# A change to a kernel

A Trainium2 kernel in Tile for eight cores. Each change is traced through the code before it is run; then its result is given, and at the end why.

## The inputs

From the reference program:

~~~python
kernel_name = 'mk_xattn_seq_d1_seqx_r2_80a393'
~~~

The reference program's inputs, by name, type and shape, before any split over the cores:

~~~text
x: bfloat16 [16, 512, 512]
ctx_1024: bfloat16 [16, 512, 512]
L0_xattn_Wq: bfloat16 [512, 512]
L0_xattn_bq: bfloat16 [512]
L0_xattn_Wk: bfloat16 [512, 512]
L0_xattn_bk: bfloat16 [512]
L0_xattn_Wv: bfloat16 [512, 512]
L0_xattn_bv: bfloat16 [512]
L0_xattn_Wo: bfloat16 [512, 512]
L0_xattn_bo: bfloat16 [512]
L0_xattn_ln1_g: bfloat16 [512]
L0_xattn_ln1_b: bfloat16 [512]
L0_xattn_W1: bfloat16 [512, 2048]
L0_xattn_b1: bfloat16 [2048]
L0_xattn_W2: bfloat16 [2048, 512]
L0_xattn_b2: bfloat16 [512]
L0_xattn_ln2_g: bfloat16 [512]
L0_xattn_ln2_b: bfloat16 [512]
~~~

## The kernel

This version passes the check below.

~~~python
from contextlib import ExitStack
import concourse.bass as bass
import concourse.tile as tile
from concourse import mybir
from concourse.libnrt import PhysicalAddress, get_dma_mask_from_physical, logical_to_physical_core_id
from concourse.masks import make_identity
BF = mybir.dt.bfloat16
F32 = mybir.dt.float32
I32 = mybir.dt.int32
AF = mybir.ActivationFunctionType
OP = mybir.AluOpType
ENG = mybir.EngineType
CORES = ("core_a", "core_b", "hbm")
SHIFT = 28.0
SCALE = 1.0 / (32.0 ** 0.5)
RL_LO = 1.7e-38
RL_HI = 1.6e32
VAR_HI = 1e30
ET_BUFS = 7
def input_shard_spec():
    return {"x": (CORES, None, None), "ctx_1024": (CORES, None, None)}
def kernel(tc, ins, outs):
    nc = tc.nc
    out = outs[0][:, :, :].rearrange("(r b) (n p) d -> r b n p d", b=2, p=128)
    x, cx = ins["x"], ins["ctx_1024"]
    W = {k: ins["L0_xattn_" + k] for k in
         ("Wq", "bq", "Wk", "bk", "Wv", "bv", "Wo", "bo", "ln1_g", "ln1_b", "W1", "b1", "W2", "b2", "ln2_g", "ln2_b")}
    with ExitStack() as es:
        P1 = es.enter_context(tc.sbuf_pool(name="const", bufs=1))
        PW = es.enter_context(tc.sbuf_pool(name="work", bufs=3))
        PD = es.enter_context(tc.psum_pool(name="ps_d", bufs=4))
        PS = es.enter_context(tc.psum_pool(name="ps_s", bufs=1))
        early = ExitStack()
        PX = early.enter_context(tc.sbuf_pool(name="early", bufs=1))
        ident = P1.tile([128, 128], BF, name="ident")
        make_identity(nc, ident[:])
        ctile = PX.tile([128, 4, 512], BF, name="ctile")
        cT = [PX.tile([128, 4, 512], BF, name=f"cT{b}") for b in range(2)]
        xT = [PX.tile([128, 4, 512], BF, name=f"xT{b}") for b in range(2)]
        xtile = [P1.tile([128, 4, 512], BF, name=f"xtile{b}") for b in range(2)]
        w = {k: (P1 if k == "Wo" else PX).tile([128, 4, 512], BF, name="w" + k) for k in ("Wq", "Wk", "Wv", "Wo")}
        w1 = P1.tile([128, 4, 2048], BF, name="w1")
        w2 = P1.tile([128, 16, 512], BF, name="w2")
        brow = P1.tile([32, 128], BF, name="brow")
        bc = {}
        def ld(t, src):
            nc.sync.dma_start(out=t[:], in_=src.rearrange("(n p) d -> p n d", p=128))
        def ldbc(k, eng):
            bc[k] = P1.tile([128, 512], BF, name="bc_" + k)
            eng.dma_start(out=bc[k][:], in_=W[k].rearrange("(o d) -> o d", o=1).broadcast_to([128, 512]))
        def ldT(dst, src):
            nc.sync.dma_start_transpose(out=dst[:], in_=src)
        def ldhalves(t, src):
            for i in range(2):
                nc.sync.dma_start(out=t[:, 2 * i:2 * i + 2, :],
                                  in_=src[256 * i:256 * i + 256].rearrange("(n p) d -> p n d", p=128))
        def ldcols(k):
            for i in range(2):
                nc.sync.dma_start(out=w[k][:, :, 256 * i:256 * i + 256],
                                  in_=W[k][:, 256 * i:256 * i + 256].rearrange("(n p) d -> p n d", p=128))
        ldhalves(ctile, cx[0])
        ldcols("Wk")
        for i, k in enumerate(("bk", "bq", "ln1_g", "ln1_b")):
            nc.scalar.dma_start(out=brow[4 * i:4 * i + 4, :], in_=W[k].rearrange("(t p) -> t p", p=128))
        nc.scalar.dma_start(out=brow[16:32, :], in_=W["b1"].rearrange("(t p) -> t p", p=128))
        ldT(xT[0], x[0])
        ldcols("Wq")
        ldbc("bv", nc.sync)
        ld(w["Wv"], W["Wv"])
        ldT(cT[1], cx[1])
        ldT(xT[1], x[1])
        ld(xtile[0], x[0])
        ldbc("bo", nc.sync)
        ld(w["Wo"], W["Wo"])
        ld(xtile[1], x[1])
        for k in ("ln1_g", "ln1_b", "b2"):
            ldbc(k, nc.sync)
        nc.sync.dma_start(out=w1[:], in_=W["W1"].rearrange("(n p) d -> p n d", p=128))
        zero = P1.tile([128, 512], BF, name="zero")
        nc.vector.memset(zero[:], 0.0)
        onec = P1.tile([128, 1], BF, name="onec")
        nc.vector.memset(onec[:], 1.0)
        nshift = P1.tile([128, 1], F32, name="nshift")
        nc.vector.memset(nshift[:], -SHIFT)
        nhalf = P1.tile([128, 1], F32, name="nhalf")
        nc.vector.memset(nhalf[:], -0.5)
        mask = P1.tile([128, 128], BF, name="mask")
        mask0 = P1.tile([128, 128], BF, name="mask0")
        nc.gpsimd.memset(mask[:], 1.0)
        nc.gpsimd.affine_select(out=mask[:], in_=mask[:], pattern=[[1, 128]], compare_op=OP.is_gt,
                                fill=0.0, base=0, channel_multiplier=-1)
        nc.gpsimd.tensor_copy(mask0[:], mask[:])
        nc.gpsimd.memset(mask0[0:1, 0:1], 1.0)
        bcol = P1.tile([128, 32], F32, name="bcol")
        BK, BQ, G1, B1L, BF1 = 0, 4, 8, 12, 16
        V, qT, kT, cN = [], [], [], []
        for b in range(2):
            V.append(PX.tile([128, 4, 16, 33], BF, name=f"V{b}"))
            nc.gpsimd.memset(V[b][:, :, :, 32:33], 1.0)
            qT.append(PX.tile([128, 4, 512], BF, name=f"qT{b}"))
            kT.append(PX.tile([128, 4, 512], BF, name=f"kT{b}"))
            cN.append(P1.tile([128, 4, 512], BF, name=f"cN{b}"))
        rls = P1.tile([128, 8, 16], F32, name="rls")
        mvs = P1.tile([128, 8, 2], F32, name="mvs")
        x1T = [P1.tile([128, 4, 512], BF, name=f"x1T{b}") for b in range(2)]
        x1 = [P1.tile([128, 4, 512], BF, name=f"x1_{b}") for b in range(2)]
        hT = P1.tile([128, 16, 512], BF, name="hT")
        bcb2 = P1.tile([128, 512], BF, name="bcb2")
        last = {}
        def acc(dt=F32):
            return PD.tile([128, 512], dt, name="d")
        def transpose_one(dst, src, n, on_act=False):
            p = acc(BF)
            for t in range(4):
                nc.tensor.transpose(p[:, 128 * t:128 * t + 128], src[:, n, 128 * t:128 * t + 128], ident[:])
            o, i = dst[:, :, 128 * n:128 * n + 128], p[:].rearrange("p (t q) -> p t q", t=4)
            if on_act:
                nc.scalar.copy(o, i)
            else:
                nc.vector.tensor_copy(o, i)
        def proj(dst, wt, src, m, bias, on_act=False, cols=slice(0, 512)):
            p = acc()
            for t in range(4):
                nc.tensor.matmul(p[:, cols], lhsT=wt[:, t, 128 * m:128 * m + 128], rhs=src[:, t, cols],
                                 start=(t == 0), stop=(t == 3))
            if on_act:
                nc.scalar.activation(dst[:, m, cols], p[:, cols], AF.Identity, bias=bcol[:, bias + m:bias + m + 1])
            else:
                nc.vector.tensor_scalar(out=dst[:, m, cols], in0=p[:, cols], scalar1=bcol[:, bias + m:bias + m + 1],
                                        scalar2=None, op0=OP.add)
        def vproj(b, cT, n):
            p = acc()
            for t in range(4):
                nc.tensor.matmul(p[:], lhsT=cT[:, t, 128 * n:128 * n + 128], rhs=w["Wv"][:, t, :],
                                 start=(t == 0), stop=(t == 3))
            nc.vector.tensor_tensor(out=V[b][:, n, :, 0:32], in0=p[:].rearrange("p (h d) -> p h d", d=32),
                                    in1=bc["bv"][:].rearrange("p (h d) -> p h d", d=32), op=OP.add)
        ets = {}
        def score_step(b, items):
            ps = PS.tile([128, 4, 512], F32, name="s")
            e = PX.tile([128, 4, 512], BF, name="et", bufs=ET_BUFS)
            N = 0
            diag = []
            for g, kb, k in items:
                q0 = max(128 * kb, 256 * k)
                w_ = 256 * k + 256 - q0
                for j in range(4):
                    r = 32 * j
                    nc.tensor.matmul(ps[:, j, N:N + w_], lhsT=kT[b][r:r + 32, g, 128 * kb:128 * kb + 128],
                                     rhs=qT[b][r:r + 32, g, q0:q0 + w_], start=True, stop=True)
                if kb >= 2 * k:
                    diag.append((kb, e[:, :, N:N + 128]))
                ets[b, g, kb, k] = (e, N - q0)
                N += w_
            nc.scalar.activation(e[:, :, 0:N], ps[:, :, 0:N], AF.Exp, bias=nshift[:], scale=SCALE)
            def masks():
                for i, (kb, d) in enumerate(diag):
                    mk = mask0 if kb == 0 else mask
                    eng = nc.gpsimd if i == len(diag) - 1 else nc.vector
                    eng.tensor_tensor(out=d, in0=d, in1=mk[:].unsqueeze(1).broadcast_to([128, 4, 128]), op=OP.mult)
            return masks
        def av_half(b, g, k):
            pc = PD.tile([128, 512], F32, name="d")
            for q in range(2):
                qb = 2 * k + q
                for h in range(4):
                    o = pc[:, 132 * q + 33 * h:132 * q + 33 * h + 33]
                    seq = [x for x in (2, 3, 1, 0) if x <= qb]
                    for i, kb in enumerate(seq):
                        e, off = ets[b, g, kb, k]
                        off += 128 * qb
                        nc.tensor.matmul(o, lhsT=e[:, h, off:off + 128], rhs=V[b][:, kb, 4 * g + h, :],
                                         start=(i == 0), stop=(i == len(seq) - 1))
            pv = pc[:, 0:264].rearrange("p (s e) -> p s e", e=33)
            rl = rls[:, 4 * b + g, 8 * k:8 * k + 8]
            nc.vector.reciprocal(rl, pv[:, :, 32])
            nc.vector.tensor_tensor(out=cN[b][:, 2 * k:2 * k + 2, 128 * g:128 * g + 128].rearrange("p q (h d) -> p q h d", d=32),
                                    in0=pv[:, :, 0:32].rearrange("p (q h) d -> p q h d", h=4),
                                    in1=rl.rearrange("p (q h) -> p q h", h=4).unsqueeze(3).broadcast_to([128, 2, 4, 32]),
                                    op=OP.mult)
            if g == 3 and k == 0:
                nc.vector.memset(cN[b][0:1, 0, :], 0.0)
        def safe_attention(b):
            for h in range(16):
                g, r = h // 4, 32 * (h % 4)
                for qb in range(4):
                    nk = 128 * qb + 128
                    ps = PD.tile([128, 512], F32, name="d")
                    nc.tensor.matmul(ps[:, 0:nk], lhsT=qT[b][r:r + 32, g, 128 * qb:128 * qb + 128],
                                     rhs=kT[b][r:r + 32, g, 0:nk], start=True, stop=True)
                    sc = PW.tile([128, 512], F32, name="s1", bufs=4)
                    nc.vector.tensor_copy(sc[:, 0:nk], ps[:, 0:nk])
                    diag = sc[:, 128 * qb:nk]
                    if qb == 0:
                        nc.gpsimd.affine_select(out=diag[:, 1:128], in_=diag[:, 1:128], pattern=[[-1, 127]], compare_op=OP.is_gt,
                                                fill=-1e30, base=-1, channel_multiplier=1)
                    else:
                        nc.gpsimd.affine_select(out=diag, in_=diag, pattern=[[-1, 128]], compare_op=OP.is_gt,
                                                fill=-1e30, base=0, channel_multiplier=1)
                    m = PW.tile([128, 1], F32, name="fm")
                    nc.vector.reduce_max(m[:], sc[:, 0:nk], axis=mybir.AxisListType.X)
                    nc.vector.tensor_scalar(out=m[:], in0=m[:], scalar1=-SCALE, scalar2=None, op0=OP.mult)
                    e = PW.tile([128, 512], BF, name="fe", bufs=2)
                    nc.scalar.activation(e[:, 0:nk], sc[:, 0:nk], AF.Exp, bias=m[:], scale=SCALE)
                    pt = PD.tile([128, 512], BF, name="d")
                    for k in range(qb + 1):
                        nc.tensor.transpose(pt[:, 128 * k:128 * k + 128], e[:, 128 * k:128 * k + 128], ident[:])
                    eT = PW.tile([128, 512], BF, name="y")
                    nc.vector.tensor_copy(eT[:, 0:nk], pt[:, 0:nk])
                    pc = PD.tile([128, 512], F32, name="d")
                    for k in range(qb + 1):
                        nc.tensor.matmul(pc[:, 0:33], lhsT=eT[:, 128 * k:128 * k + 128], rhs=V[b][:, k, h, :],
                                         start=(k == 0), stop=(k == qb))
                    fr = PW.tile([128, 1], F32, name="fr")
                    nc.vector.reciprocal(fr[:], pc[:, 32:33])
                    nc.vector.tensor_scalar(out=cN[b][:, qb, 32 * h:32 * h + 32], in0=pc[:, 0:32],
                                            scalar1=fr[:], scalar2=None, op0=OP.mult)
            nc.vector.memset(cN[b][0:1, 0, :], 0.0)
        def rstd(mv):
            rs = PW.tile([128, 1], F32, name="rs", bufs=5)
            nc.vector.tensor_scalar(out=rs[:], in0=mv[:, 1:2], scalar1=1e-5, scalar2=None, op0=OP.add)
            last[ENG.Pool] = nc.gpsimd.tensor_tensor(out=rs[:], in0=rs[:], in1=nhalf[:], op=OP.pow)
            return rs
        ctxT = [P1.tile([128, 4, 512], BF, name="ctxT")] * 2
        def o_proj(b, n):
            p = acc()
            for t in range(4):
                last[ENG.PE] = nc.tensor.matmul(p[:], lhsT=ctxT[b][:, t, 128 * n:128 * n + 128], rhs=w["Wo"][:, t, :],
                                 start=(t == 0), stop=(t == 3))
            s = PW.tile([128, 512], F32, name="s1", bufs=4)
            nc.vector.tensor_tensor(out=s[:], in0=p[:], in1=xtile[b][:, n, :], op=OP.add)
            st = PW.tile([128, 6], F32, name="st", bufs=4)
            nc.vector.bn_stats(st[:], s[:])
            mv = mvs[:, 4 * b + n, :]
            last[ENG.DVE] = nc.vector.bn_aggr(mv, st[:])
            rs = rstd(mv)
            def norm():
                nc.vector.tensor_scalar(out=cN[b][:, n, :], in0=s[:], scalar1=mv[:, 0:1], scalar2=rs[:],
                                        op0=OP.subtract, op1=OP.mult)
            return norm
        def x_norm(b, n):
            xn = cN[b][:, n, :]
            pt = acc(BF)
            for t in range(4):
                nc.tensor.transpose(pt[:, 128 * t:128 * t + 128], xn[:, 128 * t:128 * t + 128], ident[:])
            for t in range(4):
                o, i = x1T[b][:, t, 128 * n:128 * n + 128], pt[:, 128 * t:128 * t + 128]
                if t % 2 and b == 1:
                    nc.scalar.activation(o, i, AF.Identity, bias=bcol[:, B1L + t:B1L + t + 1], scale=bcol[:, G1 + t:G1 + t + 1])
                else:
                    nc.vector.tensor_scalar(out=o, in0=i, scalar1=bcol[:, G1 + t:G1 + t + 1],
                                            scalar2=bcol[:, B1L + t:B1L + t + 1], op0=OP.mult, op1=OP.add)
        def x1_op(b, n):
            xn = cN[b][:, n, :]
            nc.gpsimd.tensor_tensor(out=x1[b][:, n, :], in0=xn, in1=bc["ln1_g"][:], op=OP.mult)
            nc.gpsimd.tensor_tensor(out=x1[b][:, n, :], in0=x1[b][:, n, :], in1=bcb2[:], op=OP.add)
        def out_proj(b):
            for n in range(4):
                transpose_one(ctxT[b], cN[b], n)
            for n in range(4):
                o_proj(b, n)()
            for n in range(4):
                x_norm(b, n)
            if b == 0:
                for n in range(4):
                    x1_op(b, n)
        def ffn1(b, m, lo=0, hi=512, on_act=True):
            p = acc()
            for t in range(4):
                nc.tensor.matmul(p[:, 0:hi - lo], lhsT=w1[:, t, 128 * m:128 * m + 128], rhs=x1T[b][:, t, lo:hi],
                                 start=(t == 0), stop=(t == 3))
            if on_act:
                last[ENG.Activation] = nc.scalar.activation(hT[:, m, lo:hi], p[:, 0:hi - lo], AF.Relu,
                                                            bias=bcol[:, BF1 + m:BF1 + m + 1])
            else:
                nc.vector.tensor_scalar(out=hT[:, m, lo:hi], in0=p[:, 0:hi - lo], scalar1=bcol[:, BF1 + m:BF1 + m + 1],
                                        scalar2=0.0, op0=OP.add, op1=OP.max)
        yos = {(0, n): P1.tile([128, 512], BF, name=f"yo0{n}") for n in range(4)}
        def ffn2_mm(p, n, lo=0, hi=16):
            for m in range(lo, hi):
                nc.tensor.matmul(p, lhsT=hT[:, m, 128 * n:128 * n + 128], rhs=w2[:, m, :],
                                 start=(m == 0), stop=(m == 15))
        def ffn2_ln(b, n, p):
            s = PW.tile([128, 512], F32, name="s1", bufs=4)
            nc.vector.tensor_tensor(out=s[:], in0=p, in1=x1[b][:, n, :], op=OP.add)
            st = PW.tile([128, 6], F32, name="st", bufs=4)
            nc.vector.bn_stats(st[:], s[:])
            mv = PW.tile([128, 2], F32, name="mv")
            nc.vector.bn_aggr(mv[:], st[:])
            rs = rstd(mv)
            y = PW.tile([128, 512], F32, name="y2")
            nc.vector.scalar_tensor_tensor(out=y[:], in0=s[:], scalar=mv[:, 0:1], in1=bc["ln2_g"][:],
                                           op0=OP.subtract, op1=OP.mult)
            nc.vector.scalar_tensor_tensor(out=yos[b, n][:], in0=y[:], scalar=rs[:], in1=bc["ln2_b"][:],
                                           op0=OP.mult, op1=OP.add)
        def T0(dst, src, n, a=False):
            return lambda: transpose_one(dst, src, n, a)
        def XB(b, n):
            return lambda: nc.gpsimd.tensor_tensor(out=xtile[b][:, n, :], in0=xtile[b][:, n, :], in1=bc["bo"][:], op=OP.add)
        def K(b, m, a=False):
            return lambda: proj(kT[b], w["Wk"], cT[b], m, BK, a)
        def Q(b, m, a=False):
            return lambda: proj(qT[b], w["Wq"], xT[b], m, BQ, a)
        def Qh(b, m, k, a=False):
            return lambda: proj(qT[b], w["Wq"], xT[b], m, BQ, a, slice(256 * k, 256 * k + 256))
        def Vp(b, n):
            return lambda: vproj(b, cT[b], n)
        def AV(b, g, k):
            return lambda: av_half(b, g, k)
        def DT(b, n):
            return lambda: nc.sync.dma_start_transpose(out=ctxT[b][:, :, 128 * n:128 * n + 128], in_=cN[b][:, n, :])
        def DX(b, n):
            return lambda: nc.sync.dma_start_transpose(out=x1T[b][:, :, 128 * n:128 * n + 128], in_=cN[b][:, n, :])
        def XS(b, k):
            def f():
                for t in range(4):
                    o = x1T[b][:, t, 256 * k:256 * k + 256]
                    nc.vector.tensor_scalar(out=o, in0=o, scalar1=bcol[:, G1 + t:G1 + t + 1],
                                            scalar2=bcol[:, B1L + t:B1L + t + 1], op0=OP.mult, op1=OP.add)
            return f
        def O(b, n):
            def f():
                norms[b, n] = o_proj(b, n)
            return f
        norms = {}
        def XN(b, n):
            return lambda: norms[b, n]()
        def X1(n):
            return lambda: x1_op(0, n)
        def F(h, lo, hi, both=True):
            def f():
                for m in range(lo, hi):
                    ffn1(0, m, 256 * h, 256 * h + 256, not both or m % 2 == 1)
            return f
        def BB():
            nc.gpsimd.tensor_tensor(out=bcb2[:], in0=bc["ln1_b"][:], in1=bc["b2"][:], op=OP.add)
        def W2(i):
            return lambda: nc.sync.dma_start(out=w2[:, 4 * i:4 * i + 4, :],
                                             in_=W["W2"][512 * i:512 * i + 512].rearrange("(n p) d -> p n d", p=128))
        def LD2(k):
            return lambda: ldbc(k, nc.sync)
        slots = [
            [Q(0, 1), Vp(0, 0)], [Q(0, 2), Vp(0, 1)], [Q(0, 3), AV(0, 0, 0), Vp(0, 2)], [Vp(0, 3), AV(0, 1, 0), Qh(0, 0, 1), K(1, 0), XB(0, 0)],
            [AV(0, 2, 0), K(1, 1), AV(0, 3, 0), DT(0, 0), DT(0, 1), Qh(1, 0, 0), XB(0, 1)], [K(1, 2), Q(1, 1)],
            [K(1, 3), Q(1, 2)], [O(0, 0), O(0, 1), XN(0, 0), DX(0, 0)], [Q(1, 3), XN(0, 1), DX(0, 1), Vp(1, 0)],
            [Vp(1, 1), AV(0, 0, 1), Qh(1, 0, 1), XB(0, 2), W2(0), W2(1)], [Vp(1, 2), Vp(1, 3), XB(0, 3), XS(0, 0), W2(2), W2(3)],
            [AV(0, 1, 1), F(0, 0, 3)], [AV(0, 2, 1), AV(0, 3, 1), DT(0, 2), DT(0, 3), F(0, 3, 4), LD2("ln2_g"), LD2("ln2_b")],
            [F(0, 4, 7), AV(1, 0, 0), AV(1, 1, 0)], [O(0, 2), AV(1, 2, 0), AV(1, 3, 0), DT(1, 0), DT(1, 1), F(0, 7, 8), XB(1, 0)],
            [O(0, 3), XN(0, 2), DX(0, 2), F(0, 8, 10), XB(1, 1)],
            [F(0, 10, 12), XN(0, 3), DX(0, 3), F(0, 12, 14)], [O(1, 0), F(0, 14, 16)],
            [XS(0, 1), AV(1, 0, 1), O(1, 1), F(1, 0, 1)], [XN(1, 0), DX(1, 0), F(1, 1, 5)],
            [XN(1, 1), DX(1, 1), AV(1, 1, 1), F(1, 5, 8)],
        ]
        kv0, kv1 = [(0, 0), (1, 0)], [(2, 1), (3, 1)]
        def pack(p, q):
            return [[(0, *p), (0, *q), (1, *q)], [(1, *p), (2, *p)], [(2, *q), (3, *p), (3, *q)]]
        full = [[(g, 0, 1), (g, 1, 1)] for g in range(4)]
        h0, h1 = pack(*kv0), pack(*kv1)
        tail = [full[0], full[1], h1[0], full[2], h1[1], full[3], h1[2]]
        steps = [(0, it) for it in [[(g, *kv0[0]), (g, *kv0[1])] for g in range(4)] + tail] + [(1, it) for it in h0 + tail]
        with tc.manual_schedule(engines={ENG.PE, ENG.Pool, ENG.DVE, ENG.SP}):
            pw = PS.tile([128, 4, 512], F32, name="s")
            for _ in range(8):
                nc.tensor.matmul(pw[:, 0, :], lhsT=zero[:, 0:128], rhs=zero[:], start=True, stop=True)
            for n in range(4):
                T0(cT[0], ctile, n, n % 2 == 1)()
            pb = PD.tile([128, 512], BF, name="d")
            nc.tensor.transpose(pb[:, 0:32], brow[:], ident[0:32, 0:32])
            nc.vector.tensor_copy(bcol[:], pb[:, 0:32])
            for k in range(2):
                proj(kT[0], w["Wk"], cT[0], 0, BK, True, slice(256 * k, 256 * k + 256))
            K(0, 1, True)()
            K(0, 2)()
            Qh(0, 0, 0, True)()
            K(0, 3)()
            masks = lambda: None
            for i, fill in enumerate(slots):
                now = score_step(*steps[i])
                masks()
                masks = now
                for f in fill:
                    f()
            masks()
            F(1, 8, 10, False)()
            AV(1, 2, 1)()
            F(1, 10, 11, False)()
            AV(1, 3, 1)()
            DT(1, 2)()
            DT(1, 3)()
            XS(1, 0)()
            XB(1, 2)()
            XB(1, 3)()
            BB()
            c1 = P1.tile([128, 128], F32, name="c1")
            nc.vector.tensor_scalar(out=c1[:], in0=rls[:].rearrange("p a b -> p (a b)"), scalar1=RL_LO, scalar2=None, op0=OP.is_ge)
            cnt = P1.tile([128, 2], F32, name="cnt")
            c2 = P1.tile([128, 128], F32, name="c2")
            nc.vector.scalar_tensor_tensor(out=c2[:], in0=rls[:].rearrange("p a b -> p (a b)"), scalar=RL_HI, in1=c1[:],
                                           op0=OP.is_le, op1=OP.mult, accum_out=cnt[:, 0:1])
            F(1, 11, 16, False)()
            p2 = PS.tile([128, 4, 512], F32, name="s")
            ffn2_mm(p2[:, 0, :], 0, 0, 10)
            O(1, 2)()
            for eng, ins in last.items():
                with tc.issue_after(ins.ins):
                    tc.mark_branch_hint_location("safe", "LikelyTaken", engines=(eng,))
            O(1, 3)()
            ffn2_mm(p2[:, 0, :], 0, 10, 16)
            XN(1, 2)()
            DX(1, 2)()
            XN(1, 3)()
            DX(1, 3)()
            for n in range(4):
                X1(n)()
            c3 = P1.tile([128, 8], F32, name="c3")
            nc.vector.tensor_scalar(out=c3[:], in0=mvs[:, :, 1], scalar1=VAR_HI, scalar2=None, op0=OP.is_le)
            nc.vector.reduce_sum(cnt[:, 1:2], c3[:], axis=mybir.AxisListType.X)
            cntb = P1.tile([128, 2], BF, name="cntb")
            nc.vector.tensor_copy(cntb[:], cnt[:])
            ffn2_mm(p2[:, 1, :], 1)
            pf = PD.tile([128, 512], F32, name="d")
            nc.tensor.matmul(pf[0:1, 0:1], lhsT=cntb[:, 0:1], rhs=onec[:], start=True, stop=False)
            nc.tensor.matmul(pf[0:1, 0:1], lhsT=cntb[:, 1:2], rhs=onec[:], start=False, stop=True)
            bad = P1.tile([1, 1], I32, name="bad")
            flagged = nc.vector.tensor_scalar(out=bad[:], in0=pf[0:1, 0:1], scalar1=128 * 136 - 0.5, scalar2=None, op0=OP.is_lt)
            XS(1, 1)()
            ffn2_mm(p2[:, 2, :], 2)
            SEQS = (ENG.PE, ENG.Activation, ENG.DVE, ENG.Pool)
            flag = nc.values_load(bad[0:1, 0:1], engines=SEQS, min_val=0, max_val=1,
                                  skip_runtime_bounds_check_because="the value is the 0 or 1 of a comparison")
            ffn2_mm(p2[:, 3, :], 3)
        with tc.If(flag != 0, preferred_fallthrough_block=True, label="safe"):
            safe_attention(0)
            safe_attention(1)
            out_proj(0)
            out_proj(1)
            for m in range(16):
                ffn1(0, m)
            for n in range(4):
                ffn2_mm(p2[:, n, :], n)
        early.close()
        PR = es.enter_context(tc.sbuf_pool(name="recv", bufs=1))
        yos.update({(1, n): PR.tile([128, 512], BF, name=f"yo1{n}") for n in range(4)})
        recv = [PR.tile([128, 7, 512], BF, name=f"recv{i}") for i in range(8)]
        with tc.collective(replica_groups=[list(range(8))], shared_outs=[r[:] for r in recv], sems=8) as cc:
            def gather(sem, items, first=False, split=False):
                for arm in tc.SwitchCoreId([ENG.Pool, ENG.SP], n=512):
                    rank = arm.logical % 8
                    node = arm.node_id_4 if hasattr(arm, "node_id_4") else int(arm) // 128
                    if rank == 0:
                        if first:
                            cc.wait_entry_barrier(synchronizes=[r[:] for r in recv])
                        for b, n, c in items:
                            nc.sync.dma_start(out=out[0, b, n][:, c], in_=yos[b, n][:, c])
                        tot = 0
                        for s in range(1, 8):
                            src = logical_to_physical_core_id(arm.logical + s, node & 1, trn_type="TRN2")
                            tot += bin(get_dma_mask_from_physical(src, arm.pa.phys)).count("1")
                        if not split:
                            cc.wait_inc(cc.sems[sem], tot * len(items), acquire=[recv[4 * b + n][:, :, c] for b, n, c in items])
                        for i, (b, n, c) in enumerate(items):
                            if split:
                                cc.wait_inc(cc.sems[sem + i], tot, acquire=[recv[4 * b + n][:, :, c]])
                            nc.sync.dma_start(out=out[1:8, b, n].rearrange("r p d -> p r d")[:, :, c], in_=recv[4 * b + n][:, :, c])
                    else:
                        dst = logical_to_physical_core_id(arm.logical - rank, node & 1, trn_type="TRN2")
                        pa = PhysicalAddress.from_phys(dst)
                        mask_ = get_dma_mask_from_physical(arm.pa.phys, dst)
                        for i, (b, n, c) in enumerate(items):
                            cc.remote_dma(recv[4 * b + n][:, rank - 1, c], yos[b, n][:, c],
                                          remote_sem=cc.sems[sem + i * split],
                                          pid=pa.pnc, routing_id=pa.rid, dma_engine_mask=mask_)
            ALL, LEFT, RIGHT = slice(0, 512), slice(0, 256), slice(256, 512)
            with tc.manual_schedule(engines={ENG.Pool}):
                ffn2_ln(0, 0, p2[:, 0, :])
                ffn2_ln(0, 1, p2[:, 1, :])
                gather(0, [(0, 0, ALL), (0, 1, ALL)], True)
                for n in range(2, 4):
                    ffn2_ln(0, n, p2[:, n, :])
                    gather(n - 1, [(0, n, ALL)])
                for n in range(4):
                    x1_op(1, n)
            for m in range(16):
                ffn1(1, m)
            for n in range(2):
                p = acc()
                ffn2_mm(p[:], n)
                ffn2_ln(1, n, p[:])
                gather(3 + n, [(1, n, ALL)])
            with tc.manual_schedule(engines={ENG.DVE}):
                for n in range(2, 4):
                    s = PW.tile([128, 512], F32, name="s1", bufs=4)
                    st = PW.tile([128, 2, 6], F32, name="st2", bufs=2)
                    for i, c in enumerate((LEFT, RIGHT)):
                        p = acc()
                        for m in range(16):
                            nc.tensor.matmul(p[:, 0:256], lhsT=hT[:, m, 128 * n:128 * n + 128], rhs=w2[:, m, c],
                                             start=(m == 0), stop=(m == 15))
                        nc.vector.tensor_tensor(out=s[:, c], in0=p[:, 0:256], in1=x1[1][:, n, c], op=OP.add)
                        nc.vector.bn_stats(st[:, i, :], s[:, c])
                    mv = PW.tile([128, 2], F32, name="mv")
                    nc.vector.bn_aggr(mv[:], st[:])
                    rs = rstd(mv)
                    y = PW.tile([128, 512], F32, name="y2")
                    for c in (LEFT, RIGHT) if n == 3 else (ALL,):
                        nc.vector.scalar_tensor_tensor(out=y[:, c], in0=s[:, c], scalar=mv[:, 0:1], in1=bc["ln2_g"][:, c],
                                                       op0=OP.subtract, op1=OP.mult)
                        nc.vector.scalar_tensor_tensor(out=yos[1, n][:, c], in0=y[:, c], scalar=rs[:], in1=bc["ln2_b"][:, c],
                                                       op0=OP.mult, op1=OP.add)
                    if n == 2:
                        gather(5, [(1, 2, ALL)])
            gather(6, [(1, 3, LEFT), (1, 3, RIGHT)], split=True)
~~~

## The check

Each version is built for the chip and then run in the instruction-level simulator with its race detector on. The run must end, and the outputs must be finite and agree with the reference within bounds. A version can fail by a data race, a semaphore race, a deadlock, NaN or inf, wrong values, a read of memory that it has not written, or a refusal by the build. The simulator fills memory that was never written with NaN and refuses most reads of bytes that still belong to an earlier tile. Tile gives a tile its slot at its first write; tiles of one tag take their slots in the order in which the code first writes them, while other ready work may be reordered; a deadlock over slots is found when the kernel is built. The race detector takes semaphore waits and drains, with what follows from them, as order. Queue order serves between TensorE's matmuls and transposes, except in the row-tile case below; on another engine it does not order a compute instruction's write after an earlier compute instruction's read, whatever the distance. It also counts as data races, when nothing orders them, two engines on one PSUM bank and 32-partition quadrant, reads included; two matmuls from different row tiles of one tiling mode into one bank and quadrant; and two Pool instructions in which different Q7 cores both read or both write the same 16 partitions, the cores being counted from each operand's start partition. A wait on an engine's compute instruction covers its earlier compute instructions. Most reads of SBUF or PSUM bytes last written under another tensor's name are refused, padding included.

## Change 1, to the kernel above

~~~diff
--- before.py
+++ after.py
@@ -50,21 +50,19 @@
             eng.dma_start(out=bc[k][:], in_=W[k].rearrange("(o d) -> o d", o=1).broadcast_to([128, 512]))
         def ldT(dst, src):
             nc.sync.dma_start_transpose(out=dst[:], in_=src)
-        def ldhalves(t, src):
-            for i in range(2):
-                nc.sync.dma_start(out=t[:, 2 * i:2 * i + 2, :],
-                                  in_=src[256 * i:256 * i + 256].rearrange("(n p) d -> p n d", p=128))
-        def ldcols(k):
-            for i in range(2):
-                nc.sync.dma_start(out=w[k][:, :, 256 * i:256 * i + 256],
-                                  in_=W[k][:, 256 * i:256 * i + 256].rearrange("(n p) d -> p n d", p=128))
-        ldhalves(ctile, cx[0])
-        ldcols("Wk")
+        def ldcols(k, i):
+            nc.sync.dma_start(out=w[k][:, :, 256 * i:256 * i + 256],
+                              in_=W[k][:, 256 * i:256 * i + 256].rearrange("(n p) d -> p n d", p=128))
+        for i in range(2):
+            nc.sync.dma_start(out=ctile[:, 2 * i:2 * i + 2, :],
+                              in_=cx[0][256 * i:256 * i + 256].rearrange("(n p) d -> p n d", p=128))
+            ldcols("Wk", i)
         for i, k in enumerate(("bk", "bq", "ln1_g", "ln1_b")):
             nc.scalar.dma_start(out=brow[4 * i:4 * i + 4, :], in_=W[k].rearrange("(t p) -> t p", p=128))
         nc.scalar.dma_start(out=brow[16:32, :], in_=W["b1"].rearrange("(t p) -> t p", p=128))
         ldT(xT[0], x[0])
-        ldcols("Wq")
+        ldcols("Wq", 0)
+        ldcols("Wq", 1)
         ldbc("bv", nc.sync)
         ld(w["Wv"], W["Wv"])
         ldT(cT[1], cx[1])
@@ -344,12 +342,12 @@
             [AV(0, 2, 0), K(1, 1), AV(0, 3, 0), DT(0, 0), DT(0, 1), Qh(1, 0, 0), XB(0, 1)], [K(1, 2), Q(1, 1)],
             [K(1, 3), Q(1, 2)], [O(0, 0), O(0, 1), XN(0, 0), DX(0, 0)], [Q(1, 3), XN(0, 1), DX(0, 1), Vp(1, 0)],
             [Vp(1, 1), AV(0, 0, 1), Qh(1, 0, 1), XB(0, 2), W2(0), W2(1)], [Vp(1, 2), Vp(1, 3), XB(0, 3), XS(0, 0), W2(2), W2(3)],
-            [AV(0, 1, 1), F(0, 0, 3)], [AV(0, 2, 1), AV(0, 3, 1), DT(0, 2), DT(0, 3), F(0, 3, 4), LD2("ln2_g"), LD2("ln2_b")],
+            [AV(0, 1, 1), AV(0, 2, 1), F(0, 0, 1)], [AV(0, 3, 1), DT(0, 2), DT(0, 3), F(0, 1, 4), LD2("ln2_g"), LD2("ln2_b")],
             [F(0, 4, 7), AV(1, 0, 0), AV(1, 1, 0)], [O(0, 2), AV(1, 2, 0), AV(1, 3, 0), DT(1, 0), DT(1, 1), F(0, 7, 8), XB(1, 0)],
-            [O(0, 3), XN(0, 2), DX(0, 2), F(0, 8, 10), XB(1, 1)],
+            [XN(0, 2), DX(0, 2), O(0, 3), F(0, 8, 10), XB(1, 1)],
             [F(0, 10, 12), XN(0, 3), DX(0, 3), F(0, 12, 14)], [O(1, 0), F(0, 14, 16)],
-            [XS(0, 1), AV(1, 0, 1), O(1, 1), F(1, 0, 1)], [XN(1, 0), DX(1, 0), F(1, 1, 5)],
-            [XN(1, 1), DX(1, 1), AV(1, 1, 1), F(1, 5, 8)],
+            [XS(0, 1), AV(1, 0, 1), XN(1, 0), DX(1, 0), O(1, 1), F(1, 0, 1)], [F(1, 1, 5)],
+            [F(1, 5, 7), XN(1, 1), DX(1, 1), AV(1, 1, 1), F(1, 7, 8)],
         ]
         kv0, kv1 = [(0, 0), (1, 0)], [(2, 1), (3, 1)]
         def pack(p, q):
@@ -362,17 +360,23 @@
             pw = PS.tile([128, 4, 512], F32, name="s")
             for _ in range(8):
                 nc.tensor.matmul(pw[:, 0, :], lhsT=zero[:, 0:128], rhs=zero[:], start=True, stop=True)
-            for n in range(4):
-                T0(cT[0], ctile, n, n % 2 == 1)()
+            def Kh(m, k, a=True):
+                proj(kT[0], w["Wk"], cT[0], m, BK, a, slice(256 * k, 256 * k + 256))
+            T0(cT[0], ctile, 0)()
+            T0(cT[0], ctile, 1)()
+            Kh(0, 0)
+            Kh(1, 0)
+            T0(cT[0], ctile, 2)()
+            T0(cT[0], ctile, 3)()
             pb = PD.tile([128, 512], BF, name="d")
             nc.tensor.transpose(pb[:, 0:32], brow[:], ident[0:32, 0:32])
             nc.vector.tensor_copy(bcol[:], pb[:, 0:32])
-            for k in range(2):
-                proj(kT[0], w["Wk"], cT[0], 0, BK, True, slice(256 * k, 256 * k + 256))
-            K(0, 1, True)()
+            Kh(0, 1)
+            Kh(1, 1)
             K(0, 2)()
+            Kh(3, 0)
             Qh(0, 0, 0, True)()
-            K(0, 3)()
+            Kh(3, 1, False)
             masks = lambda: None
             for i, fill in enumerate(slots):
                 now = score_step(*steps[i])
~~~

### Trace

1. Hunks in order.
 - Loads: `ldhalves` goes; `ldcols(k, i)` now loads one column half; the SP queue interleaves halves of `ctile` and `wWk`; "Wq" becomes two calls.
 - `slots`: AV(0,2,1) moves to slot 11, two F(0) pieces to slot 12; XN(0,2)/DX(0,2) precede O(0,3) in slot 15; XN(1,0)/DX(1,0) move to slot 18; XN(1,1)/DX(1,1)/AV(1,1,1) sit after F(1,5,7) in slot 20.
 - Prologue: new `Kh`; all four T0 copies go to DVE; `Kh(0, 0)` and `Kh(1, 0)` stand before the `pb` transpose and the write of `bcol`; kT group 1 and group 3 come in halves. Touched: tags "d" and "s", `cT[0]`, `kT[0]`, `bcol`.

2. Load hunk. For i=0 the DMA writes `ctile[:, 0:2, :]` from rows 0..255, then `w["Wk"][:, :, 0:256]`; for i=1, `ctile[:, 2:4, :]` from rows 256..511, then columns 256..511. The union is what was loaded before, all 512 columns and 4 row blocks. Shapes match: [128, 2, 512] and [128, 4, 256]. "Wq" gets i=0 and i=1. The loop variable `i` is rebound by the next `for i, k in enumerate(...)` with no use between. Every byte keeps a writer, and readers depend on it through the tile.

3. Score steps for the slot moves. Steps 0..3 are k=0 of b=0; steps 4..10 are full0, full1, h1[0], full2, h1[1], full3, h1[2]; 11..13 are h0 of b=1; 14..20 its tail. The total is 21, equal to the number of slots.
 - AV(0,2,1) at slot 11 reads `ets[0,2,0..1,1]` (step 7), `(0,2,2,1)` (step 8) and `(0,2,3,1)` (step 10). All precede slot 11, and the masks of step 10 are emitted after `score_step(*steps[11])` and before the fills. The inputs exist.

4. Do the 7 "et" slots still turn over? Step i finds a slot free once the tiles through step i-7 have had their last reads. For step 12, step 5's tile is last read by AV(0,1,1) in slot 11. For step 14, step 7's is last read by AV(0,2,1), now slot 11, earlier than before. For step 16, step 9's is last read by AV(0,3,1) in slot 12. For step 17, step 10's, same reader. For step 18, step 11's, read by AV(1,*,0) in slots 13 and 14. Each last reader is issued in an earlier slot than the step it makes room for, so no cycle forms here.

5. Norm moves. XN(0,2) needs `norms[0, 2]`, set by O(0,2) in slot 14; it runs in slot 15. XN(1,0) needs O(1,0), slot 17; it runs in 18. XN(1,1) needs O(1,1), slot 18; it runs in 20. `cN[1][:, 0, :]` was read by DT(1,0) in slot 14 before XN(1,0) overwrites it, and Tile tracks that reader. With "s1" at `bufs=4`, at most two `s` tiles are pending, and the moves shorten their lives.

6. F moves. F(0, 0, 1), F(0, 1, 4), F(0, 4, 7) cover m=0..6; 7, 8..15 follow. F(1): 0, 1..4, 5..6, 7, then 8..15 after the loop. Every m in 0..15 is covered for both halves. F(0) reads `x1T[0]` columns 0..255, scaled by XS(0,0) in slot 10; F(1) reads 256..511, scaled by XS(0,1) at the start of slot 18. DX(0,3) in slot 16 precedes it.

7. Prologue, run by hand. The first T0 calls write `cT[0]` columns 0..127 and 128..255. `Kh(0, 0)` calls `proj(..., 0, BK, True, slice(0, 256))`: four matmuls over `w["Wk"][:, t, 0:128]` and `src[:, t, 0:256]`, both ready. `Kh(1, 0)` uses weight columns 128..255, also ready.
 The evacuation is `nc.scalar.activation(dst[:, m, cols], p[:, cols], AF.Identity, bias=bcol[:, bias + m:bias + m + 1])`, so it reads `bcol[:, 0:1]` and then `bcol[:, 1:2]`.

8. Who has written `bcol` by then? It is made by `bcol = P1.tile([128, 32], F32, name="bcol")`, with no memset. The one write printed is `nc.vector.tensor_copy(bcol[:], pb[:, 0:32])`. In the new order this follows `Kh(0, 0)`, `Kh(1, 0)` and two more T0 calls. Before the change it preceded every `proj`.

9. Could dependency tracking repair the order? ACT is not among the manually scheduled engines, so could that activation drift after the copy? Dependencies follow the order in which the code issues accesses: the activation is an earlier reader and the copy a later writer, so the edge between them is write-after-read, making the copy wait for the activation. No edge makes the activation wait for the copy. Reordering ready work cannot move it past a writer that depends on it.

10. The consequence: a tile takes its slot at its first write, so `bcol` has no written bytes, and not yet a slot, when first read. Whether that is refused when traced or when the bytes are read, it is a read of never-written memory. If the bytes were merely taken, they would be NaN as a per-partition bias, filling `kT[0][:, 0, 0:256]` and the first scores.

11. Remaining prologue. `Kh(0,1)`, `Kh(1,1)`, `K(0, 2)`, `Kh(3, 0)`, `Kh(3, 1, False)` follow the copy and complete all four groups of `kT[0]` before any score reads groups 2 and 3. `p[:, cols]` is written and read over the same 256 columns, so no unwritten PSUM is read. Tag "d" takes one tile per call, each evacuated at once, with 4 slots. T0 on DVE writes bf16 to SBUF from PSUM, a legal form.

12. Weighing. Loads, slot moves, "et" turnover and norms hold. The `bcol` read is certain on every schedule and lies at the start of the kernel, ahead of anything else. The forecast is a read of unwritten memory, with a builder refusal or a NaN as other faces of the same fault.

Verdict before the run: it reads memory that it has not written, or goes out of bounds (chance of passing: 3 in 100).

### Result

The version read memory that it had not written, or went out of bounds.

~~~text
concourse.bass_interp.WorkerFailure: Worker process crashed during simulation: 1 (exit code 1), 2 (exit code 1), 3 (exit code 1), 4 (exit code 1), 5 (exit code 1), 6 (exit code 1), 7 (exit code 1), 8 (exit code 1)
Worker 1 raised RuntimeError: Attempt to read data for sbuf tensor bcol_171 (id: 32) accessed memory that's uninitialized
(The other workers' errors are in this exception's `raised`, and on stderr.)
~~~

## Trying a fix

Steps 7 to 10 found it. The refused read of `bcol_171` is the bias operand of the activations in `Kh(0, 0)` and `Kh(1, 0)`. Those calls now precede `nc.vector.tensor_copy(bcol[:], pb[:, 0:32])`; the repair must put that write first, keeping the early halves.

~~~diff
--- before.py
+++ after.py
@@ -365,11 +365,11 @@
             T0(cT[0], ctile, 0)()
             T0(cT[0], ctile, 1)()
+            pb = PD.tile([128, 512], BF, name="d")
+            nc.tensor.transpose(pb[:, 0:32], brow[:], ident[0:32, 0:32])
+            nc.vector.tensor_copy(bcol[:], pb[:, 0:32])
             Kh(0, 0)
             Kh(1, 0)
             T0(cT[0], ctile, 2)()
             T0(cT[0], ctile, 3)()
-            pb = PD.tile([128, 512], BF, name="d")
-            nc.tensor.transpose(pb[:, 0:32], brow[:], ident[0:32, 0:32])
-            nc.vector.tensor_copy(bcol[:], pb[:, 0:32])
             Kh(0, 1)
             Kh(1, 1)
~~~

All 32 columns of `bcol` are written from `brow` before any `proj` reads them, so each activation waits for the copy. The five loads of `brow` already stand earlier. Tag "d" keeps its four slots and each tile its immediate evacuation, with no space added. The two early halves still precede the later transposes. The slot moves have not yet run past this fault; their inputs and buffer reuse show no cycle, leaving a small risk. Chance of passing: 93 in 100.

The patched version passed the check.

The run confirms the cure: with the transpose of `brow` and its copy ahead of `Kh(0, 0)`, the whole version ends within bounds; it was not run on a chip. No hunk of the change was tested alone. The patch gives up one overlap: on TensorE's queue the two early halves now stand behind a transpose that needs all five loads of `brow`. The block could also stand before the first `T0`.

## Why change 1 failed

The deciding rule is the check's: most reads of unwritten memory are refused, that of an activation's bias operand among them. Where the code places the read before the write, tracked dependencies only hold that write behind the read. Before the change, the place of the copy ahead of the first `proj` protected these lines.

A chip would be harmed: as the Trainium skill's page "ScalarE: Activation LUTs" states, ACTIVATE computes func(scale * in + bias), so whatever bytes were there would be added to columns 0..255 of groups 0 and 1 of `kT[0]`, with nothing later in the main path recomputing them (not run).

The trace in hindsight. The forecast was right. Steps 7 to 9 decided it. Two details are false without touching the verdict. Step 4 has step 11's "et" tile read in slots 13 and 14, but that tile holds only groups 0 and 1 and is read by `AV(1, 0, 0)` and `AV(1, 1, 0)`, both in slot 13. Step 5 says that the moves shorten the lives of the `s` tiles, but `XN(1, 1)` now stands behind `F(1, 5, 7)`, so the tile of `O(1, 1)` is held over more instructions; at most two are still pending against four slots. The result settles the doubt left in step 10, whether the refusal comes at build or at the read: the kernel was built, and the simulator workers crashed on the read. Step 10's NaN in `kT[0]` was conditional and was not reached. The patched version keeps the loads and slot moves of change 1 as they were and passes, which fits what the trace concluded on loads, slot moves, "et" turnover and norm moves.

To carry over. When a helper call is moved earlier, check each operand it reads, also one taken from the enclosing scope such as a bias column, for a writer that still precedes it; tracked dependencies order a later write after the read and do not supply the missing value.
